# Two-layer GRU followed by a routed mixture-of-experts layer

A Trainium2 kernel in raw Bass, and a series of changes to it. Each change is traced through the code, then its result is given.

The kernel walks one unrolled list of slots; in each slot layer 0 runs step `s` and layer 1 runs step `s - LAG`, with 16 steps to a chunk and two alternating semaphore sets per layer. PE adds the recurrent products into `r_sums[l]` (banks 0 and 1) and `sums[l]` (banks 2 and 3), VectorE transposes and scans them, ScalarE applies Tanh, and the pool engine prepares halves and copies state. While a chunk runs, ScalarE places the biases and PE the input projections of the next chunk in the other half of `sums[l]`. The work of each `Mixture` (router, shared units and eight experts in banks 4 to 6) is placed by `add` into half-slots between the recurrent instructions. Order between engines comes from semaphore waits only: chiefly the step semaphores of `sets`, and for a mixture the counts that `add` assigns and `mixture_at` waits for.

## The inputs

The reference program's inputs, by name, type and shape:

~~~text
x: float32 [2, 1024, 256]
cond_1024: float32 [2, 256]
L0_cond_W_in: float32 [256, 256]
L0_cond_b_in: float32 [256]
L0_cond_Wih0: float32 [768, 256]
L0_cond_Whh0: float32 [768, 256]
L0_cond_bih0: float32 [768]
L0_cond_bhh0: float32 [768]
L0_cond_Wih1: float32 [768, 256]
L0_cond_Whh1: float32 [768, 256]
L0_cond_bih1: float32 [768]
L0_cond_bhh1: float32 [768]
L0_cond_W_out: float32 [256, 256]
L0_cond_b_out: float32 [256]
L0_cond_W_gate: float32 [256, 256]
L0_cond_b_gate: float32 [256]
L1_cond_router_W: float32 [512, 8]
L1_cond_router_bias: float32 [8]
L1_cond_w1: float32 [256, 512]
L1_cond_w3: float32 [256, 512]
L1_cond_w2: float32 [512, 256]
L1_cond_W1e: float32 [8, 256, 256]
L1_cond_W2e: float32 [8, 256, 256]
~~~

## The kernel

This version passes the check below. Parts that the changes do not touch are left out, as marked.

~~~python
from contextlib import ExitStack
import concourse.bass as bass
from concourse import mybir
from concourse.alu_op_type import AluOpType as ALU
ACT = mybir.ActivationFunctionType
AX = mybir.AxisListType
F32 = mybir.dt.float32
P = 128
B, T, D = 2, 1024, 256
KT = D // P
NQ = 4
U = D // NQ
UB = U // 32
NGATE = 4
CH = 16
ROWS = CH * B
GROUPS = 6 * [8 * CH] + [7 * CH, 5 * CH, 4 * CH]
LAG = CH + 3
SHORT = 56 * CH
BIAS_STEPS = {1: 2, 2: 3}
ELT = 4
ROW = 2 + UB * ELT
STEP = B * ROW
HS, E, HE = 512, 8, 256
TB = 512
TG = max(GROUPS) * B
SH = HS // P
UNITS = [("s", i) for i in range(SH)] + [("e", i) for i in range(E)]
def places_biases(t):
    return CH <= t < T - CH
def r_first(l, t):
    s = t + LAG * l
    return s % CH not in ((0, 4, 8, 12) if s >= SHORT else (4, 12))
def projection_pieces(l):
    return {4: 0, 12: 1} if l == 0 else {0: 0, 1: 1}
def mixing_pieces():
    free = [s for s in range(1, GROUPS[0]) if s % CH > 2]
    pieces = [(i, q, kt) for i in range(KT, KT * B * T // TB) for q in range(2) for kt in range(KT)]
    return dict(zip(free, pieces))
class Mixture:
    def __init__(self, first, steps, window):
        self.first, self.end, self.steps, self.window = first, first + steps, steps, window
        self.begin = self.end + LAG + 5
        self.sparse = window >= GROUPS[0]
        self.pieces = range(2 if steps > 5 * CH else 1)
        self.y_done = f"y{KT - 1}{self.pieces[-1]}"
        self.ops = {k: [] for k in ("pe", "act", "dve")}
        self.when, self.value, self.engine, self.signals = {}, {}, {}, {}
    def transfer(self, name, after, took):
        self.when[name], self.engine[name], self.value[name] = self.when[after] + took, "spread", 32
        self.signals[name] = after
    def add(self, engine, name, waits, issue, beside=False, even=False):
        last = self.ops[engine][-1][0] if self.ops[engine] else -1
        gap = lambda w: 2 if engine == "pe" and self.engine[w] != "pe" else 0 if engine != "pe" and self.engine[w] == "pe" else 1
        h = max([self.when[w] + gap(w) for w in waits] + [last + (0 if beside else 1)])
        while self.busy(engine, h) or even and self.sparse and h % 2:
            h += 1
        assert h < 2 * self.window, (name, h)
        done_before = [n for n, e in self.engine.items() if e == engine and self.half(n) == h // self.window]
        self.when[name], self.engine[name], self.value[name] = h, engine, len(done_before) + 1
        self.ops[engine].append((h, name, waits, issue))
    def busy(self, engine, h):
        j, part = (h // 2 + self.begin) % CH, h % 2
        if engine == "pe":
            return j in projection_pieces(part ^ 1) or part == 1 and (self.sparse or self.window > 5 * CH and j % 8 != 6)
        if engine == "act":
            return ((j - LAG) if part else j) % CH in BIAS_STEPS or self.sparse and part == 1
        return (j, part) in ((13, 0), (1, 1), (2, 1))
    def half(self, name):
        return self.when[self.signals.get(name, name)] // self.window
    def total(self, engine, half):
        return sum(1 for n, e in self.engine.items() if e == engine and self.half(n) == half)
    def past_half(self, engine, half):
        mine = [o for o in self.ops[engine] if o[0] // self.window == half]
        late = [k for k, o in enumerate(mine) if any(self.half(w) != half for w in o[2])]
        if late or half == 0:
            k = max(late, default=0)
            return half, k + 1, mine[k][0]
        before = [o for o in self.ops[engine] if o[0] // self.window == half - 1]
        return half - 1, len(before), before[-1][0]
    def past_slot(self, half):
        return max(max(self.past_half(k, half)[2] for k in self.ops), half * self.window) // 2
def gru_moe_kernel(nc, a, out):
    with ExitStack() as ctx:
        def sb(name, *shape):
            return ctx.enter_context(nc.sbuf_tensor(name, list(shape), F32))
        def sem(name):
            return ctx.enter_context(nc.semaphore(name))
        w_in = sb("w_in", P, KT, D)
        w_x = [sb(f"w_x{l}", P, KT, NQ, 3 * U) for l in range(2)]
        w_h = [sb(f"w_h{l}", P, KT, NQ, 3 * U) for l in range(2)]
        biases = [sb(f"biases{l}", P, NGATE * U) for l in range(2)]
        w_out = sb("w_out", P, KT, D)
        w_gate = sb("w_gate", P, KT, D)
# ... lines 95 to 123 left out
        NB = TG // 32
# ... lines 125 to 138 left out
        comb = sb("comb", 32, NB, 32)
        comb_t = sb("comb_t", P, TG)
        c_all = sb("c_all", P, E, TG)
        act_t = [sb(f"act_t{i}", P, KT, TG) for i in range(2)]
        mid = sb("mid", P, 2, TG)
        hid = [sb(f"hid{i}", P, KT, TG) for i in range(2)]
        weights = nc.dram_tensor("weights", (E, TG), F32, kind="Internal").ap()
        banks = [ctx.enter_context(nc.psum_tensor(f"bank{i}", [P, 512], F32)) for i in range(8)]
        r_sums = [[banks[l][:, p * U:(p + 1) * U] for p in range(2)] for l in range(2)]
        sums = [[banks[2 + l][:, p * NGATE * U:(p + 1) * NGATE * U] for p in range(2)] for l in range(2)]
        acc = banks[4][:, :].rearrange("p (m n) -> p m n", m=KT)
        ups = [banks[5 + i][:, :].rearrange("p (m n) -> p m n", n=TG) for i in range(2)]
        n_scan = [banks[l][:, 2 * U:2 * U + 3 * B * UB] for l in range(2)]
        n_first = [banks[7][:, 3 * ROWS * UB * l:3 * ROWS * UB * (l + 1)].rearrange("p (r b e) -> p r b e", b=UB, e=3) for l in range(2)]
        s_ld = sem("s_ld")
        s_xld = [sem(f"s_xld{i}") for i in range(B * T // TB)]
        s_bld = sem("s_bld")
        s_wld = [sem(f"s_wld{l}") for l in range(2)]
        s_mld = sem("s_mld")
        s_set = sem("s_set")
        s_bias = sem("s_bias")
        s_zero = sem("s_zero")
        s_mps = sem("s_mps")
        s_cps = sem("s_cps")
        s_mix = sem("s_mix")
# ... lines 164 to 169 left out
        KINDS = ("r", "pe", "turn", "for_n", "n", "for_h", "h", "pool", "bias", "x", "xn", "go")
        sets = [[{k: sem(f"s_{k}{l}_{p}") for k in KINDS} for p in range(2)] for l in range(2)]
        m_sets = [{k: sem(f"m_{k}_{p}") for k in ("pe", "dve", "act", "spread", "out", "go")} for p in range(2)]
        def numbers(semaphores):
            nums = [s.num for s in semaphores.values()]
            assert nums == list(range(nums[0], nums[0] + len(nums)))
            return range(nums[0], nums[0] + len(nums))
        first_loads = [(w_in, "w_in"), (b_in, "b_in"), (cond, "cond"), (w_gate, "w_gate"), (b_gate, "b_gate"), (w_r, "w_r")]
        gru_loads = [[(w_x[l], f"w_x{l}"), (w_h[l], f"w_h{l}")] for l in range(2)]
        late_loads = [(w_out, "w_out"), (w_1, "w_1"), (w_3, "w_3"), (w_2, "w_2"), (w_1e, "w_1e"), (w_2e, "w_2e"),
                      (b_out, "b_out"), (b_r, "b_r")]
        NTB = B * T // TB
        def load_x(sp, nb):
            sp.dma_start(x_t[:, :, nb * TB:(nb + 1) * TB], a["x_t"][:, :, nb * TB:(nb + 1) * TB]).then_inc(s_xld[nb], 16)
        def own_rows(j):
            return slice(B * j, B * j + B)
        def cell_part(ap, e):
            return ap.rearrange("p (r x) -> p r x", x=ROW)[:, :, 2 + e::ELT]
        def step_rows(l, j):
            return cells[l][:, j * STEP:(j + 1) * STEP]
        def step_cells(l, j, first=2):
            return cells[l][:, j * STEP + first:(j + 1) * STEP - 2 + first]
        def held(l):
            return cell_part(cells[l][:], 1).rearrange("p r k -> p k r")
        def state_tile(l, j, kt):
            return held(l)[:, kt, 0:B * (j + 1)]
        def schedule(s0, n):
            for s in range(s0, s0 + n):
                yield s, (s if s < T else None), (s - LAG if 0 <= s - LAG < T else None)
        def by_columns(pe, ps, w, x, start, stop):
            for g in range(NQ):
                strip = slice(32 * g, 32 * g + 32)
                mm = pe.matmul(ps[strip], w[:, strip], x, start=start, stop=stop, tile_position=(0, 32 * g),
                               skip_group_check=True)
            return mm
        def feature_tile(w, m):
            return w[:, m * P:(m + 1) * P]
        def mix_input(pe, i, q, kt):
            nb, m = divmod(i, KT)
            if q == kt == 0:
                if m == 0:
                    pe.wait_ge(s_xld[nb], 16)
                if i >= 3:
                    pe.wait_ge(s_mix, B * (i - 2))
            at = TB // 2 * q
            mm = by_columns(pe, banks[4 + i % 3][:, at:at + TB // 2], feature_tile(w_in[:, kt], m),
                            x_t[:, kt, nb * TB + at:nb * TB + at + TB // 2], q == kt == 0, kt == KT - 1)
            if q == 1 and kt == KT - 1:
                mm.then_inc(s_mps, 1)
        def place_biases(pe, l):
            for p in range(2):
                for g in range(NQ):
                    strip = slice(32 * g, 32 * g + 32)
                    pe.matmul(sums[l][p][strip], ones[:, :], w_b[l][:, g, :], start=p == 0, stop=False,
                              tile_position=(0, 32 * g), skip_group_check=True)
                    mm = pe.matmul(r_sums[l][p][strip], ones[:, :], w_b[l][:, g, 2 * U:3 * U], start=p == 0, stop=False,
                                   tile_position=(0, 32 * g), skip_group_check=True)
            mm.then_inc(s_bps, 1)
        def project_all(pe, l, p, kt):
            for g in range(NQ):
                mm = pe.matmul(sums[l][p][32 * g:32 * g + 32, U:], stage[l][:, kt, :], w_x[l][:, kt, g, :],
                               start=False, stop=False, tile_position=(0, 32 * g), skip_group_check=True)
            return mm
        def recur(pe, l, t):
            p, j = t // CH % 2, t % CH
            s = sets[l][p]
            if j:
                pe.wait_ge(s["h"], j)
            elif t >= CH:
                pe.wait_ge(sets[l][1 - p]["h"], CH)
            if j == 0:
                pe.wait_ge(sets[l][1 - p]["xn"], 1)
            if j == CH - 1 and (l == 0 or t < T - 1):
                pe.wait_ge(s["go"], 1)
            if r_first(l, t):
                for kt in range(KT):
                    for g in range(NQ):
                        mm = pe.matmul(r_sums[l][p][32 * g:32 * g + B * (j + 1)], state_tile(l, j, kt), w_h[l][:, kt, g, 2 * U:],
                                       start=False, stop=False, tile_position=(0, 32 * g), skip_group_check=True)
                mm.then_inc(s["r"], 1)
            if j in BIAS_STEPS.values() and places_biases(t):
                pe.wait_ge(s["bias"], [*BIAS_STEPS.values()].index(j) + 1)
            width = 2 * U if r_first(l, t) else 3 * U
            for kt in range(KT):
                for g in range(NQ):
                    mm = pe.matmul(sums[l][p][32 * g:32 * g + B * (j + 1), 0:width], state_tile(l, j, kt), w_h[l][:, kt, g, 0:width],
                                   start=False, stop=False, tile_position=(0, 32 * g), skip_group_check=True)
            mm.then_inc(s["pe"], 1)
        def project_at(pe, l, s, staged):
            kt = projection_pieces(l)[s % CH]
            p = s // CH % 2
            t = s if l == 0 else s - 1 - LAG
            if kt == 0:
                pe.wait_ge(sets[0][p]["pool"], staged)
                if l == 1 and s // CH == 1:
                    pe.wait_ge(s_wld[1], 16 * len(gru_loads[1]))
                if t >= CH:
                    pe.wait_ge(sets[l][p]["bias"], len(BIAS_STEPS))
            if t >= 0:
                pe.wait_ge(sets[l][p]["turn"], 2 * (t % CH) + 2)
            mm = project_all(pe, l, 1 - p, kt)
            if kt == KT - 1:
                mm.then_inc(sets[l][p]["x"], 1)
        def pe_slots(pe, s0, n, base):
            for s, t0, t1 in schedule(s0, n):
                j = s % CH
                if t0 is not None:
                    recur(pe, 0, t0)
                if s in MIXING:
                    mix_input(pe, *MIXING[s])
                if j in projection_pieces(1) and CH <= s < T + CH:
                    project_at(pe, 1, s, 1)
                mixture_at(pe, "pe", s, 0, base)
                if t1 is not None:
                    recur(pe, 1, t1)
                if j in projection_pieces(0) and s < T - CH:
                    project_at(pe, 0, s, 2)
                mixture_at(pe, "pe", s, 1, base)
        def blocks(ap):
            return ap.rearrange("p (b i) -> p b i", i=32)
        def take_r(v, l, p):
            v.tensor_copy(r_sums[l][p], sums[l][p][:, 2 * U:3 * U])
        def take_n(v, l, p):
            v.transpose(n_second[l][p][:, :, :, 2].rearrange("p i b -> p b i"),
                        blocks(sums[l][p][:, 3 * U:])).then_inc(sets[l][1 - p]["xn"], 1)
        def dve_turn_r(v, l, t):
            p, j = t // CH % 2, t % CH
            s = sets[l][p]
            if r_first(l, t):
                v.wait_ge(s["r"], sum(r_first(l, i) for i in range(t - j, t + 1)))
                at = r_sums[l][p]
            else:
                v.wait_ge(s["pe"], j + 1)
                at = sums[l][p][:, 2 * U:3 * U]
            if j == CH - 1 and t < T - 1:
                v.wait_ge(s["go"], 1)
            v.transpose(r_pre[l][:].rearrange("p i b -> p b i"), blocks(at)).then_inc(s["turn"], 1)
        def dve_turn_nz(v, l, t):
            p, j = t // CH % 2, t % CH
            s = sets[l][p]
            v.wait_ge(s["pe"], j + 1)
            if j == 0:
                v.wait_ge(sets[l][1 - p]["xn"], 1)
            v.transpose(n_first[l][:, :, :, 2].rearrange("p i b -> p b i"), blocks(sums[l][p][:, 0:U])).then_inc(s["for_n"], 1)
            v.transpose(z_pre[l][:].rearrange("p i b -> p b i"), blocks(sums[l][p][:, U:2 * U])).then_inc(s["turn"], 1)
        def dve_n(v, l, t):
            p, j = t // CH % 2, t % CH
            s = sets[l][p]
            own = own_rows(j)
            v.wait_ge(s["for_n"], 2 * (j + 1))
            v.tensor_tensor_scan(n_scan[l], n_first[l][:, own].rearrange("p i b e -> p (i b e)"),
                                 n_second[l][p][:, own].rearrange("p i b e -> p (i b e)"), 0.0, ALU.mult, ALU.add)\
                .then_inc(s["n"], 1)
        def dve_h(v, l, t):
            p, j = t // CH % 2, t % CH
            s = sets[l][p]
            v.wait_ge(s["for_h"], 2 * (j + 1))
            if j == CH // 2:
                v.wait_ge(s["pool"], 1)
            v.tensor_tensor_scan(step_cells(l, (j + 1) % CH, 0), factors[l][:, 2:], step_cells(l, j), 0.0, ALU.mult, ALU.add)\
                .then_inc(s["h"], 1)
        def dve_slots(v, s0, n, base):
            for s, t0, t1 in schedule(s0, n):
                c, j = divmod(s, CH)
                p = c % 2
                if t0 is not None and r_first(0, t0):
                    dve_turn_r(v, 0, t0)
                if 0 <= s - 1 - LAG < T:
                    dve_h(v, 1, s - 1 - LAG)
                if t0 is not None and not r_first(0, t0):
                    dve_turn_r(v, 0, t0)
                if t0 is not None:
                    dve_turn_nz(v, 0, t0)
                    if j == 13 and t0 < T - CH:
                        v.wait_ge(sets[0][p]["x"], 1)
                        take_r(v, 0, 1 - p)
                    dve_n(v, 0, t0)
                    if j == 13 and t0 < T - CH:
                        take_n(v, 0, 1 - p)
                mixture_at(v, "dve", s, 0, base)
                if t0 is not None:
                    dve_h(v, 0, t0)
                if t1 is not None:
                    dve_turn_r(v, 1, t1)
                    dve_turn_nz(v, 1, t1)
                if CH <= s < T + CH and j == 1:
                    v.wait_ge(sets[1][p]["x"], 1)
                    take_r(v, 1, 1 - p)
                if t1 is not None:
                    dve_n(v, 1, t1)
                if CH <= s < T + CH and j == 2:
                    take_n(v, 1, 1 - p)
                mixture_at(v, "dve", s, 1, base)
        def act_r(act, l, t):
            p, j = t // CH % 2, t % CH
            s = sets[l][p]
            own = own_rows(j)
            act.wait_ge(s["turn"], 2 * j + 1)
            if j == CH - 1 and t < T - 1:
                act.wait_ge(s["go"], 1)
            act.activation(n_second[l][p][:, own, :, 0], r_pre[l][:, own], ACT.Tanh, scale=0.5).then_inc(s["for_n"], 1)
        def act_zn(act, l, t):
            p, j = t // CH % 2, t % CH
            s = sets[l][p]
            act.wait_ge(s["turn"], 2 * j + 2)
            act.activation(cell_part(factors[l][:], 2), z_pre[l][:, own_rows(j)], ACT.Tanh, scale=0.5)
            act.wait_ge(s["n"], j + 1)
            n = n_scan[l].rearrange("p (i b e) -> p i b e", i=B, e=3)[:, :, :, 2:]
            to = step_rows(l, j).rearrange("p (i x) -> p i x", x=ROW)[:, :, 2:].rearrange("p i (b e) -> p i b e", e=ELT)[:, :, :, 0::2]
            act.activation(to, n.to_broadcast([P, B, UB, 2]), ACT.Tanh).then_inc(s["for_h"], 1)
            if j in BIAS_STEPS and places_biases(t):
                half = slice(2 * U * (j - 1), 2 * U * j)
                act.activation(sums[l][1 - p][:, half], biases[l][:, half], ACT.Identity).then_inc(s["bias"], 1)
        def mixed_tanh(act, i, b):
            nb, m = divmod(i, KT)
            if b == 0:
                act.wait_ge(s_mps, i + 1)
            act.activation(mixed[:, m, nb * TB + b:(nb + 1) * TB:B], banks[4 + i % 3][:, b::B], ACT.Tanh,
                           bias=in_bias[:, m, b:b + 1]).then_inc(s_mix, 1)
        def act_slots(act, s0, n, base):
            for s, t0, t1 in schedule(s0, n):
                done = MIXING[s - 1][0] if s - 1 in MIXING and MIXING[s - 1][1:] == (1, KT - 1) else None
                if t0 is not None:
                    act_r(act, 0, t0)
                if t0 is not None:
                    act_zn(act, 0, t0)
                if done is not None:
                    mixed_tanh(act, done, 0)
                mixture_at(act, "act", s, 0, base)
                if t1 is not None:
                    act_r(act, 1, t1)
                    act_zn(act, 1, t1)
                if done is not None:
                    mixed_tanh(act, done, 1)
                mixture_at(act, "act", s, 1, base)
        def pool_await(pool, l, t):
            p, j = t // CH % 2, t % CH
            if j:
                pool.wait_ge(sets[l][p]["h"], j)
            elif t:
                pool.wait_ge(sets[l][1 - p]["go"], 1)
                pool.wait_ge(sets[l][1 - p]["h"], CH)
        def pool_half(pool, l, t):
            p, j = t // CH % 2, t % CH
            pool.tensor_scalar(cell_part(step_rows(l, j), 3), cell_part(step_rows(l, j), 1), 0.5, None, ALU.mult)\
                .then_inc(sets[l][p]["for_h"], 1)
        HALF = ROWS // 2
        def copy_first(pool, to, l):
            pool.tensor_copy(to[:, :, 0:HALF], held(l)[:, :, B:HALF + B])
        def copy_second(pool, to, l, done):
            pool.tensor_copy(to[:, :, HALF:ROWS - B], held(l)[:, :, HALF + B:])
            pool.tensor_copy(to[:, :, ROWS - B:], held(l)[:, :, 0:B]).then_inc(done, 1)
        def gate_history(pool, mix, piece, done):
            kt, b = divmod(piece, B)
            rows = hist[:, kt, ROWS + mix.first * B + b:ROWS + mix.end * B:B]
            gated = pool.tensor_scalar(rows, rows, gate1[:, kt, b:b + 1], None, ALU.mult)
            if piece == KT * B - 1:
                gated.then_inc(done, 1)
        def pool_slots(pool, s0, n, base):
            for s, t0, t1 in schedule(s0, n):
# ... lines 430 to 434 left out
                if t0 is not None:
                    if j:
                        pool_await(pool, 0, t0)
                    pool_half(pool, 0, t0)
                    if j == CH // 2:
                        copy_first(pool, stage[1][:], 0)
                    if j == 0:
                        if c % (TB // ROWS) == TB // ROWS - 1 and c < T // CH - 1:
                            pool.wait_ge(s_mix, B * KT * ((c + 1) * ROWS // TB + 1))
                        pool.tensor_copy(stage[0][:], mixed[:, :, bass.ds(base + (c + 1) * ROWS, ROWS)])\
                            .then_inc(sets[0][p]["pool"], 1)
                if t1 is not None:
                    pool_await(pool, 1, t1)
                    pool_half(pool, 1, t1)
                    if t1 % CH == CH // 2:
# ... lines 450 to 454 left out
                    for mix in mixtures:
                        if 0 <= t1 - mix.end < KT * B:
                            done = sets[1][mix.end // CH % 2]["pool"]
                            if t1 == mix.end:
                                pool.wait_ge(done, 1)
                            gate_history(pool, mix, t1 - mix.end, done)
                if s == T + LAG:
                    pool.wait_ge(sets[1][1]["h"], CH)
                    copy_second(pool, hist[:, :, T * B:T * B + ROWS], 1, s_hist)
                    pool.wait_ge(s_hist, 1)
                    for piece in range(KT * B):
                        gate_history(pool, mixtures[-1], piece, s_hist)
        def sp_slots(sp, s0, n, base):
            for s, t0, t1 in schedule(s0, n):
# ... lines 469 to 492 left out
                if m == mix.when["comb_t"] // 2:
                    wait_for(sp, mix, "comb_t")
                    sp.dma_start(weights[:, 0:n], comb_t[0:E, 0:n]).then_inc(spread, 16)
                if m == mix.when["comb_t"] // 2 + 1:
                    sp.wait_ge(spread, 16)
                    sp.dma_start(c_all[:, :, 0:n], weights[:, 0:n].partition_broadcast(P)).then_inc(spread, 16)
                if m == mix.when[mix.y_done] // 2:
                    wait_for(sp, mix, mix.y_done)
# ... lines 501 to 503 left out
        def in_window(s):
            for mix in mixtures:
                if mix.begin <= s < mix.begin + mix.window:
                    return mix
        def before(mix):
            return mixtures[mixtures.index(mix) - 1]
        def wait_for(eng, mix, name):
            eng.wait_ge(m_sets[mix.half(name)][mix.engine[name]], mix.value[name])
        def mixture_at(eng, engine, s, part, base):
            mix = in_window(s)
            if mix is None:
                return
            h = (s - mix.begin) * 2 + part
            for at, name, waits, issue in mix.ops[engine]:
                if at != h:
                    continue
                for w in waits:
                    wait_for(eng, mix, w)
                half = h // mix.window
                if name == "out00" and mix is mixtures[0]:
                    eng.wait_ge(s_mld, 16 * len(late_loads))
                    eng.wait_ge(s_mix, B * NTB * KT)
                if name == "out00" and mix is not mixtures[0]:
                    eng.wait_ge(m_sets[1]["dve"], before(mix).value[before(mix).y_done])
                if name == "out00":
                    eng.wait_ge(sets[1][mix.end // CH % 2]["pool"] if mix is not mixtures[-1] else s_hist, 2)
                if mix.value[name] == mix.total(engine, half) and not (mix is mixtures[-1] and half == 1):
                    eng.wait_ge(m_sets[half]["go"], 1)
                issue(eng, mix.first * B).then_inc(m_sets[half][engine], 1)
        def product(ps, w, x, start, stop):
            if ps.shape[0] < P:
                return lambda pe, col: pe.matmul(ps, w, x, start=start, stop=stop, skip_group_check=True)
            return lambda pe, col: by_columns(pe, ps, w, x, start, stop)
        TILES = dict(x2=x2, y=y, mid=mid, score_th=score_th, scores=scores, comb_t=comb_t, c_all=c_all)
        BLOCKS = dict(by_tok=by_tok, top=top, rest=rest, equal=equal, lead=lead, mask=mask, sel=sel, denom=denom, big=big,
                      recip=recip, tie=tie, comb=comb)
        def views(n):
            cut = {k: t[..., 0:n] for k, t in TILES.items()}
            cut.update((k, t[:, :, 0:n // 32] if k == "by_tok" else t[:, 0:n // 32]) for k, t in BLOCKS.items())
            cut.update(acc=acc[:, :, 0:n], ups=[t[:, :, 0:n] for t in ups], act_t=[t[:, :, 0:n] for t in act_t], hid=[t[:, :, 0:n] for t in hid])
            return cut
        def plan(mix, x2, y, mid, score_th, scores, comb_t, c_all, by_tok, top, rest, equal, lead, mask, sel, denom, big, recip,
                 tie, comb, acc, ups, act_t, hid):
            TG = mix.steps * B
            TH, NB = TG // len(mix.pieces), TG // 32
            LAST = mix.pieces[-1]
            def tokens(q):
                return slice(TH * q, TH * q + TH)
            for m in range(KT):
                for kt in range(KT):
                    mix.add("pe", f"out{m}{kt}", (), lambda pe, col, m=m, kt=kt: by_columns(
                        pe, ups[0][:, m], feature_tile(w_out[:, kt], m), hist[:, kt, bass.ds(col + ROWS, TG)], m == kt == 0, kt == KT - 1))
            for m in range(KT):
                for q in mix.pieces:
                    mix.add("dve", f"x2{m}{q}", (f"out{KT - 1}{KT - 1}",), lambda v, col, m=m, q=q: v.scalar_tensor_tensor(
                        x2[:, m, tokens(q)], ups[0][:, m, tokens(q)], b_out[:, m:m + 1],
                        x_t[:, m, bass.ds(col + TH * q, TH)], ALU.add, ALU.add), even=True)
            for kt in range(KT):
                mix.add("pe", f"route{kt}", (f"x2{KT - 1}{LAST}",), product(ups[1][0:E, 0], w_r[:, kt], x2[:, kt], kt == 0, kt == KT - 1))
            for b in range(B):
                mix.add("act", f"score{b}", (f"route{KT - 1}",), lambda act, col, b=b: act.activation(
                    score_th[:, b::B], ups[1][0:E, 0, b::B], ACT.Tanh, bias=r_bias[:, b:b + 1], scale=0.5))
            def up(u):
                kind, i = UNITS[u]
                free = () if u == 0 else ("score1",) if u == 1 else (f"act{u - 2}_{KT - 1}{LAST}" if UNITS[u - 2][0] == "e" else f"hid{u - 2}_{LAST}",)
                for h in range(2):
                    for kt in range(KT):
                        if kind == "s":
                            w = feature_tile((w_1, w_3)[h][:, kt], i)
                        else:
                            w = feature_tile(w_1e[:, i, kt], h)
                        mix.add("pe", f"up{u}_{h}{kt}", free if h == kt == 0 else (),
                                product(ups[u % 2][:, h], w, x2[:, kt], h == kt == 0, kt == KT - 1))
            def nonlinear(u):
                kind, i = UNITS[u]
                bank, done = ups[u % 2], f"up{u}_{1}{KT - 1}"
                read = () if u < 2 or kind == "e" and mix is mixtures[-1] else (last_hid(u - 2),)
                if kind == "s":
                    for q in mix.pieces:
                        mix.add("act", f"act{u}_{q}", (done,) + read, lambda act, col, q=q: act.activation(
                            act_t[u % 2][:, 0, tokens(q)], bank[:, 0, tokens(q)], ACT.Tanh, scale=0.5))
                    for q in mix.pieces:
                        mix.add("dve", f"mid{u}_{q}", (f"act{u}_{LAST}",), lambda v, col, q=q: v.scalar_tensor_tensor(
                            mid[:, u % 2, tokens(q)], act_t[u % 2][:, 0, tokens(q)], 1.0, bank[:, 0, tokens(q)], ALU.add, ALU.mult))
                    freed = () if u < 2 else (f"down{u - 2}",)
                    for q in mix.pieces:
                        mix.add("dve", f"hid{u}_{q}", (f"mid{u}_{q}",) + freed, lambda v, col, q=q: v.scalar_tensor_tensor(
                            hid[u % 2][:, 0, tokens(q)], mid[:, u % 2, tokens(q)], 0.5, bank[:, 1, tokens(q)], ALU.mult, ALU.mult))
                else:
                    for m in range(KT) if LAST else (slice(0, KT),):
                        for q in mix.pieces:
                            mix.add("act", f"act{u}_{m if LAST else KT - 1}{q}", (done,) + read, lambda act, col, m=m, q=q: act.activation(
                                acted(u, m)[..., tokens(q)], bank[:, m, tokens(q)], ACT.Gelu))
            def acted(u, m):
                if mix is not mixtures[-1]:
                    return act_t[u % 2][:, m]
                return mixed[:, m, TG * (u - SH):TG * (u - SH + 1)]
            def last_hid(u):
                return f"hid{u}_{LAST}" if UNITS[u][0] == "s" else f"hid{u}_{KT - 1}{LAST}"
            def weigh(u):
                kind, i = UNITS[u]
                if kind == "e":
                    for m in range(KT):
                        for q in mix.pieces:
                            mix.add("dve", f"hid{u}_{m}{q}", (f"act{u}_{m if LAST else KT - 1}{q}", f"down{u - 2}") + (("spread",) if i == m == q == 0 else ()),
                                    lambda v, col, m=m, q=q: v.tensor_tensor(hid[u % 2][:, m, tokens(q)], acted(u, m)[:, tokens(q)],
                                                                             c_all[:, i, tokens(q)], ALU.mult), even=u < len(UNITS) - 2)
            def down(u):
                kind, i = UNITS[u]
                tiles = [w_2[:, i]] if kind == "s" else [w_2e[:, i, kt] for kt in range(KT)]
                for k, w in enumerate(tiles):
                    for m in range(KT):
                        last = k == len(tiles) - 1 and m == KT - 1
                        name = f"down{u}" if last else f"down{u}_{k}{m}"
                        mix.add("pe", name, (last_hid(u),) if k == m == 0 else (),
                                product(acc[:, m], feature_tile(w, m), hid[u % 2][:, k], u == k == m == 0, u == len(UNITS) - 1 and last))
            per_expert = [32, NB, E]
            biased = by_tok[:, 1, :, 0:E]
            in_order = order[:].unsqueeze(1).to_broadcast(per_expert)
            each = lambda t: t[:].unsqueeze(2).to_broadcast(per_expert)
            flat = lambda t: t.rearrange("p n e -> p (n e)")
            def leader(k, after, values, chosen):
                return [
                    (f"top{k}", after, lambda v, col: v.tensor_reduce(top[:], values, AX.X, ALU.max)),
                    (f"equal{k}", f"top{k}", lambda v, col: v.tensor_tensor(equal[:], values, each(top), ALU.is_equal)),
                    (f"place{k}", f"equal{k}", lambda v, col: v.tensor_tensor(equal[:], equal[:], in_order, ALU.mult)),
                    (f"lead{k}", f"place{k}", lambda v, col: v.tensor_reduce(lead[:], equal[:], AX.X, ALU.max)),
                    (f"chosen{k}", f"lead{k}", lambda v, col: v.tensor_tensor(chosen[:], equal[:], each(lead), ALU.is_equal)),
                ]
            ROUTE = [
                ("s", "score1", lambda v, col: v.tensor_scalar(scores[0:E, 0], score_th[:], 0.5, 0.5, ALU.mult, ALU.add)),
                ("s_bias", "s", lambda v, col: v.tensor_scalar(scores[0:E, 1], scores[0:E, 0], b_r[:, 0:1], None, ALU.add)),
                ("tok0", "s", lambda v, col: v.transpose(flat(by_tok[:, 0]), scores[:, 0])),
# ... lines 637 to 653 left out
            def route(n):
                for name, after, issue in ROUTE[:n]:
                    mix.add("dve", name, (after,), issue)
                del ROUTE[:n]
# ... lines 658 to 694 left out
        MIXING = mixing_pieces()
        END = mixtures[-1].begin + mixtures[-1].window
        def run(eng, slots_of):
            slots_of(eng, 0, END, 0)
        block = ctx.enter_context(nc.Block())
        NSET = 9
# ... lines 701 to 719 left out
        def _(pe):
            pe.wait_ge(s_ld, 16 * len(first_loads))
            for m in range(KT):
                for kt in range(KT):
# ... lines 724 to 736 left out
            pe.wait_ge(s_bsb, 1)
            pe.wait_ge(s_wld[0], 16 * len(gru_loads[0]))
            pe.wait_ge(s_stg, 1)
            for kt in range(KT):
# ... lines 741 to 744 left out
        def _(v):
# ... lines 746 to 757 left out
            last.then_inc(s_set, 1)
            v.wait_ge(s_ld, 16 * len(first_loads))
            v.tensor_scalar(b_gate_half[:], b_gate[:], 0.5, None, ALU.mult)
            for b in range(B):
# ... lines 762 to 770 left out
            v.wait_ge(s_gate, KT + 1)
            v.tensor_scalar(gate1[:], gate_th[:], 0.5, 1.5, ALU.mult, ALU.add).then_inc(s_bias, 1)
            for l in range(2):
                v.wait_ge(s_bps, l + 1)
                v.tensor_copy(biases[l][:], sums[l][0]).then_inc(s_bsb, 1)
            v.wait_ge(s_x0, 1)
            take_r(v, 0, 0)
# ... lines 778 to 780 left out
        def _(act):
            act.wait_ge(s_bias, 1)
            act.wait_ge(s_cps, 1)
            for m in range(KT):
                act.activation(gate_th[:, m, :], banks[0][:, B * m:B * m + B], ACT.Tanh, bias=b_gate_half[:, m:m + 1], scale=0.5)\
                   .then_inc(s_gate, 1)
            act.activation(r_bias[:], banks[1][0:E, 0:B], ACT.Identity, scale=0.5).then_inc(s_gate, 1)
            for i in range(KT):
                for b in range(B):
                    mixed_tanh(act, i, b)
            act.wait_ge(s_gate, KT + 1)
            run(act, act_slots)
        @block.gpsimd
        def _(pool):
            pool.memset(cells[1][:], 0.0).then_inc(s_zero, 1)
            pool.wait_ge(s_zero, 1)
            pool.wait_ge(s_set, NSET)
            pool.wait_ge(s_mix, B * KT)
            pool.tensor_copy(stage[0][:], mixed[:, :, 0:ROWS]).then_inc(s_stg, 1)
            pool.wait_ge(s_bias, 2)
            pool.wait_ge(s_x0, 1)
            run(pool, pool_slots)
def _gate_columns(w, order):
    import numpy as np
    g = w.reshape((3, NQ, U) + w.shape[1:])
    g = np.stack([g[i] for i in order], axis=1)
    return np.moveaxis(g.reshape((NQ, 3 * U) + w.shape[1:]), (0, 1), (-2, -1))
def _state_rows(w):
    return w.reshape((NQ, UB, 32) + w.shape[1:]).swapaxes(1, 2).reshape((P, KT) + w.shape[1:])
def _rows(w):
    return w.reshape((-1, P) + w.shape[1:]).swapaxes(0, 1)
def kernel(**inputs):
# ... lines 813 to 816 left out
    R, Z, N = 0, 1, 2
# ... lines 818 to 837 left out
    a = {k: nc.dram_tensor(f"in_{k}", v.shape, F32, kind="ExternalInput").ap() for k, v in arrays.items()}
    out = nc.dram_tensor("out_y", (P, KT, T * B), F32, kind="ExternalOutput").ap()
# ... lines 840 to 844 left out
~~~

## The check

Each version is built for the chip and then run in the instruction-level simulator with its race detector on. The run must end, and the outputs must be finite and agree with the reference within bounds. A version can fail by a data race (a PSUM bank conflict among them), a semaphore race, a deadlock, NaN or inf, wrong values, a read of memory that it has not written, or a refusal by the build. The simulator fills memory that was never written with NaN and refuses most reads of bytes that still belong to an earlier tile.

## Change 1, to the kernel above

~~~diff
--- before.py
+++ after.py
@@ -590,10 +590,10 @@
                         mix.add("dve", f"hid{u}_{q}", (f"mid{u}_{q}",) + freed, lambda v, col, q=q: v.scalar_tensor_tensor(
                             hid[u % 2][:, 0, tokens(q)], mid[:, u % 2, tokens(q)], 0.5, bank[:, 1, tokens(q)], ALU.mult, ALU.mult))
                 else:
-                    for m in range(KT) if LAST else (slice(0, KT),):
+                    for m in range(KT):
                         for q in mix.pieces:
-                            mix.add("act", f"act{u}_{m if LAST else KT - 1}{q}", (done,) + read, lambda act, col, m=m, q=q: act.activation(
-                                acted(u, m)[..., tokens(q)], bank[:, m, tokens(q)], ACT.Gelu))
+                            mix.add("act", f"act{u}_{m}{q}", (done,) + read, lambda act, col, m=m, q=q: act.activation(
+                                acted(u, m)[:, tokens(q)], bank[:, m, tokens(q)], ACT.Gelu))
             def acted(u, m):
                 if mix is not mixtures[-1]:
                     return act_t[u % 2][:, m]
@@ -605,7 +605,7 @@
                 if kind == "e":
                     for m in range(KT):
                         for q in mix.pieces:
-                            mix.add("dve", f"hid{u}_{m}{q}", (f"act{u}_{m if LAST else KT - 1}{q}", f"down{u - 2}") + (("spread",) if i == m == q == 0 else ()),
+                            mix.add("dve", f"hid{u}_{m}{q}", (f"act{u}_{m}{q}", f"down{u - 2}") + (("spread",) if i == m == q == 0 else ()),
                                     lambda v, col, m=m, q=q: v.tensor_tensor(hid[u % 2][:, m, tokens(q)], acted(u, m)[:, tokens(q)],
                                                                              c_all[:, i, tokens(q)], ALU.mult), even=u < len(UNITS) - 2)
             def down(u):
~~~

It issues the expert Gelu separately for each feature tile in every mixture, where one-piece mixtures used a single call for both tiles, and each `hid` waits for its own tile. Two things are to be checked: whether the `act` name that `up` waits for marks the last read of `ups[u % 2]`, and whether the added ScalarE operations fit within `2 * self.window`.

In a one-piece mixture `LAST` is 0, so each expert now has `act{u}_00` and `act{u}_10`, in that order on ScalarE. `up` waits for `act{u - 2}_{KT - 1}{LAST}`, which reads `act{u - 2}_10`. ScalarE's queue is strict FIFO (the Trainium skill's TensorE page), so that count also covers `act{u - 2}_00`. An expert's `hid` reads `acted(u, m)` and `c_all` and never the bank. The awaited name is therefore the bank's last read, and each `hid{u}_{m}0` waits for the call that wrote its own tile. The overwrite of `act_t[u % 2]` still waits for `last_hid(u - 2)`, VectorE's last `hid` of that unit.

ScalarE's printed operations in such a mixture become 2 scores, 4 Tanh and 16 Gelu, 22 in all. PE has 4 `out`, 2 `route`, 48 `up` and 40 `down`, 94 in all, so an expert costs eight PE half-slots against two on ScalarE. PE works through the other bank of `ups` before it returns to the one that the second Gelu reads. PE, whose list is unchanged and over four times as long, mainly sets the length held against `2 * self.window`.

Verdict: it passes the check.

Result: the version passed the check.

## Change 2, to the kernel above

~~~diff
--- before.py
+++ after.py
@@ -17,7 +17,6 @@
 GROUPS = 6 * [8 * CH] + [7 * CH, 5 * CH, 4 * CH]
 LAG = CH + 3
 SHORT = 56 * CH
-BIAS_STEPS = {1: 2, 2: 3}
 ELT = 4
 ROW = 2 + UB * ELT
 STEP = B * ROW
@@ -64,7 +63,7 @@
         if engine == "pe":
             return j in projection_pieces(part ^ 1) or part == 1 and (self.sparse or self.window > 5 * CH and j % 8 != 6)
         if engine == "act":
-            return ((j - LAG) if part else j) % CH in BIAS_STEPS or self.sparse and part == 1
+            return ((j - LAG) if part else j) % CH == 2 or self.sparse and part == 1
         return (j, part) in ((13, 0), (1, 1), (2, 1))
     def half(self, name):
         return self.when[self.signals.get(name, name)] // self.window
@@ -247,8 +246,8 @@
                         mm = pe.matmul(r_sums[l][p][32 * g:32 * g + B * (j + 1)], state_tile(l, j, kt), w_h[l][:, kt, g, 2 * U:],
                                        start=False, stop=False, tile_position=(0, 32 * g), skip_group_check=True)
                 mm.then_inc(s["r"], 1)
-            if j in BIAS_STEPS.values() and places_biases(t):
-                pe.wait_ge(s["bias"], [*BIAS_STEPS.values()].index(j) + 1)
+            if j == 3 and places_biases(t):
+                pe.wait_ge(s["bias"], 1)
             width = 2 * U if r_first(l, t) else 3 * U
             for kt in range(KT):
                 for g in range(NQ):
@@ -264,7 +263,7 @@
                 if l == 1 and s // CH == 1:
                     pe.wait_ge(s_wld[1], 16 * len(gru_loads[1]))
                 if t >= CH:
-                    pe.wait_ge(sets[l][p]["bias"], len(BIAS_STEPS))
+                    pe.wait_ge(sets[l][p]["bias"], 1)
             if t >= 0:
                 pe.wait_ge(sets[l][p]["turn"], 2 * (t % CH) + 2)
             mm = project_all(pe, l, 1 - p, kt)
@@ -377,9 +376,8 @@
             n = n_scan[l].rearrange("p (i b e) -> p i b e", i=B, e=3)[:, :, :, 2:]
             to = step_rows(l, j).rearrange("p (i x) -> p i x", x=ROW)[:, :, 2:].rearrange("p i (b e) -> p i b e", e=ELT)[:, :, :, 0::2]
             act.activation(to, n.to_broadcast([P, B, UB, 2]), ACT.Tanh).then_inc(s["for_h"], 1)
-            if j in BIAS_STEPS and places_biases(t):
-                half = slice(2 * U * (j - 1), 2 * U * j)
-                act.activation(sums[l][1 - p][:, half], biases[l][:, half], ACT.Identity).then_inc(s["bias"], 1)
+            if j == 2 and places_biases(t):
+                act.activation(sums[l][1 - p], biases[l][:], ACT.Identity).then_inc(s["bias"], 1)
         def mixed_tanh(act, i, b):
             nb, m = divmod(i, KT)
             if b == 0:
@@ -565,7 +563,7 @@
                     score_th[:, b::B], ups[1][0:E, 0, b::B], ACT.Tanh, bias=r_bias[:, b:b + 1], scale=0.5))
             def up(u):
                 kind, i = UNITS[u]
-                free = () if u == 0 else ("score1",) if u == 1 else (f"act{u - 2}_{KT - 1}{LAST}" if UNITS[u - 2][0] == "e" else f"hid{u - 2}_{LAST}",)
+                free = () if u == 0 else ("score1",) if u == 1 else (f"act{u - 2}_1" if UNITS[u - 2][0] == "e" else f"hid{u - 2}_{LAST}",)
                 for h in range(2):
                     for kt in range(KT):
                         if kind == "s":
@@ -579,11 +577,10 @@
                 bank, done = ups[u % 2], f"up{u}_{1}{KT - 1}"
                 read = () if u < 2 or kind == "e" and mix is mixtures[-1] else (last_hid(u - 2),)
                 if kind == "s":
+                    mix.add("act", f"act{u}", (done,) + read, lambda act, col: act.activation(
+                        act_t[u % 2][:, 0], bank[:, 0], ACT.Tanh, scale=0.5))
                     for q in mix.pieces:
-                        mix.add("act", f"act{u}_{q}", (done,) + read, lambda act, col, q=q: act.activation(
-                            act_t[u % 2][:, 0, tokens(q)], bank[:, 0, tokens(q)], ACT.Tanh, scale=0.5))
-                    for q in mix.pieces:
-                        mix.add("dve", f"mid{u}_{q}", (f"act{u}_{LAST}",), lambda v, col, q=q: v.scalar_tensor_tensor(
+                        mix.add("dve", f"mid{u}_{q}", (f"act{u}",), lambda v, col, q=q: v.scalar_tensor_tensor(
                             mid[:, u % 2, tokens(q)], act_t[u % 2][:, 0, tokens(q)], 1.0, bank[:, 0, tokens(q)], ALU.add, ALU.mult))
                     freed = () if u < 2 else (f"down{u - 2}",)
                     for q in mix.pieces:
@@ -591,9 +588,8 @@
                             hid[u % 2][:, 0, tokens(q)], mid[:, u % 2, tokens(q)], 0.5, bank[:, 1, tokens(q)], ALU.mult, ALU.mult))
                 else:
                     for m in range(KT) if LAST else (slice(0, KT),):
-                        for q in mix.pieces:
-                            mix.add("act", f"act{u}_{m if LAST else KT - 1}{q}", (done,) + read, lambda act, col, m=m, q=q: act.activation(
-                                acted(u, m)[..., tokens(q)], bank[:, m, tokens(q)], ACT.Gelu))
+                        mix.add("act", f"act{u}_{m if LAST else KT - 1}", (done,) + read, lambda act, col, m=m: act.activation(
+                            acted(u, m), bank[:, m], ACT.Gelu))
             def acted(u, m):
                 if mix is not mixtures[-1]:
                     return act_t[u % 2][:, m]
@@ -605,7 +601,7 @@
                 if kind == "e":
                     for m in range(KT):
                         for q in mix.pieces:
-                            mix.add("dve", f"hid{u}_{m}{q}", (f"act{u}_{m if LAST else KT - 1}{q}", f"down{u - 2}") + (("spread",) if i == m == q == 0 else ()),
+                            mix.add("dve", f"hid{u}_{m}{q}", (f"act{u}_{m if LAST else KT - 1}", f"down{u - 2}") + (("spread",) if i == m == q == 0 else ()),
                                     lambda v, col, m=m, q=q: v.tensor_tensor(hid[u % 2][:, m, tokens(q)], acted(u, m)[:, tokens(q)],
                                                                              c_all[:, i, tokens(q)], ALU.mult), even=u < len(UNITS) - 2)
             def down(u):
~~~

It merges the two ScalarE bias writes per chunk into one at step 2, and the per-piece `act` calls of the mixture into whole-tile calls. Two things are to be checked: whether the write to `sums[l][1 - p]` overlaps no PE or VectorE access to that bank, and whether the `act` names awaited in `up`, `mid` and `weigh` cover all they depend on.

At `j == 2` the write to `sums[l][1 - p]`, in bank `2 + l`, follows `act.wait_ge(s["turn"], 2 * j + 2)`. The sixth `turn` is `dve_turn_nz`'s last transpose, which waited for `pe` 3, so step 2's matmuls and transposes have ended. Step 3's `recur` first fills `r_sums[l]` in bank `l`, since `r_first` holds there for both layers, and waits for `bias` 1 before it touches `sums[l][p]`. VectorE's next read of that bank waits for step 3's `pe`. `project_at` comes at steps 4 and 12 for layer 0, 12 and 13 for layer 1, and its first piece waits for `bias` 1. One increment meets waits of one, and the bank belongs to ScalarE during the write.

`act{u}` reads every token of `bank[:, 0]`, and both `mid` pieces wait for it. An expert has `act{u}_0` and `act{u}_1` with two pieces, and a lone `act{u}_1` over `slice(0, KT)` with one. In either form `act{u - 2}_1`, awaited by `up`, is the bank's last read. `weigh` waits for the call that wrote tile `m` for all tokens.

Verdict: it passes the check.

Result: the version passed the check.

## Change 3, on top of change 2

~~~diff
--- before.py
+++ after.py
@@ -64,7 +64,7 @@
             return j in projection_pieces(part ^ 1) or part == 1 and (self.sparse or self.window > 5 * CH and j % 8 != 6)
         if engine == "act":
             return ((j - LAG) if part else j) % CH == 2 or self.sparse and part == 1
-        return (j, part) in ((13, 0), (1, 1), (2, 1))
+        return (j, part) in ((13, 0), (1, 1), (2, 1)) or self.sparse and (j, part) == (14, 0)
     def half(self, name):
         return self.when[self.signals.get(name, name)] // self.window
     def total(self, engine, half):
@@ -147,7 +147,8 @@
         sums = [[banks[2 + l][:, p * NGATE * U:(p + 1) * NGATE * U] for p in range(2)] for l in range(2)]
         acc = banks[4][:, :].rearrange("p (m n) -> p m n", m=KT)
         ups = [banks[5 + i][:, :].rearrange("p (m n) -> p m n", n=TG) for i in range(2)]
-        n_scan = [banks[l][:, 2 * U:2 * U + 3 * B * UB] for l in range(2)]
+        SCAN = 2 * 3 * ROWS * UB
+        n_scan = [banks[7][:, SCAN + 3 * B * UB * l:SCAN + 3 * B * UB * (l + 1)] for l in range(2)]
         n_first = [banks[7][:, 3 * ROWS * UB * l:3 * ROWS * UB * (l + 1)].rearrange("p (r b e) -> p r b e", b=UB, e=3) for l in range(2)]
         s_ld = sem("s_ld")
         s_xld = [sem(f"s_xld{i}") for i in range(B * T // TB)]
@@ -339,11 +340,11 @@
                     dve_turn_r(v, 0, t0)
                 if t0 is not None:
                     dve_turn_nz(v, 0, t0)
+                    dve_n(v, 0, t0)
                     if j == 13 and t0 < T - CH:
                         v.wait_ge(sets[0][p]["x"], 1)
                         take_r(v, 0, 1 - p)
-                    dve_n(v, 0, t0)
-                    if j == 13 and t0 < T - CH:
+                    if j == 14 and t0 < T - CH:
                         take_n(v, 0, 1 - p)
                 mixture_at(v, "dve", s, 0, base)
                 if t0 is not None:
@@ -351,11 +352,11 @@
                 if t1 is not None:
                     dve_turn_r(v, 1, t1)
                     dve_turn_nz(v, 1, t1)
+                if t1 is not None:
+                    dve_n(v, 1, t1)
                 if CH <= s < T + CH and j == 1:
                     v.wait_ge(sets[1][p]["x"], 1)
                     take_r(v, 1, 1 - p)
-                if t1 is not None:
-                    dve_n(v, 1, t1)
                 if CH <= s < T + CH and j == 2:
                     take_n(v, 1, 1 - p)
                 mixture_at(v, "dve", s, 1, base)
~~~

It moves `n_scan` to bank 7, puts `take_r` after `dve_n`, and delays layer 0's `take_n` to step 14, a slot now reserved in sparse mixtures. Two things are to be checked: whether VectorE leaves bank 7 alone while ScalarE reads `n_scan` there, and whether `take_n` reads `sums[0][1 - p]` while PE is not writing that bank.

`n_scan` takes columns 384 to 407 of bank 7, behind both layers' `n_first` at 0 to 383. ScalarE's Tanh reads `n_scan[0]` after `s["n"]` and then raises `for_h`. Between `dve_n(v, 0, t0)` and `dve_h(v, 0, t0)` VectorE's PSUM accesses are banks 2 and 0 (`take_r`, `take_n`) and the mixture's banks 4 to 6. `dve_h` waits for `for_h` at `2 * (j + 1)`, one from ScalarE and one from the pool per step, so layer 1's transpose into bank 7 stands behind that Tanh. After `dve_n(v, 1, t1)` come banks 3 and 1, the mixture and at most a `dve_turn_r` from bank 0; then layer 1's `dve_h` waits ahead of `dve_turn_nz(v, 0, t0)`. VectorE is strict FIFO, so bank 7 is left alone during both reads.

At step 14 `dve_turn_nz` has waited for `pe` 15, which ends that step's matmuls into bank 2, and step 12's projection was awaited as `x` in step 13. PE's next write there, step 15's `recur`, waits for `h` 15, raised by the `dve_h` queued behind `take_n`.

Verdict: it passes the check.

Result: the version passed the check.

## Change 4, on top of change 3

~~~diff
--- before.py
+++ after.py
@@ -147,8 +147,7 @@
         sums = [[banks[2 + l][:, p * NGATE * U:(p + 1) * NGATE * U] for p in range(2)] for l in range(2)]
         acc = banks[4][:, :].rearrange("p (m n) -> p m n", m=KT)
         ups = [banks[5 + i][:, :].rearrange("p (m n) -> p m n", n=TG) for i in range(2)]
-        SCAN = 2 * 3 * ROWS * UB
-        n_scan = [banks[7][:, SCAN + 3 * B * UB * l:SCAN + 3 * B * UB * (l + 1)] for l in range(2)]
+        n_scan = [banks[l][:, 2 * U:2 * U + 3 * B * UB] for l in range(2)]
         n_first = [banks[7][:, 3 * ROWS * UB * l:3 * ROWS * UB * (l + 1)].rearrange("p (r b e) -> p r b e", b=UB, e=3) for l in range(2)]
         s_ld = sem("s_ld")
         s_xld = [sem(f"s_xld{i}") for i in range(B * T // TB)]
~~~

It moves `n_scan` from bank 7 back to `banks[l]`, beside `r_sums[l]`, and keeps `take_r` after `dve_n`. Two things are to be checked: whether PE's writes to `r_sums[l]` are ordered against the scan's write of `n_scan[l]` in that bank, and whether `take_r` writes `banks[l]` only when ScalarE is not reading `n_scan[l]`.

`r_sums[l]` fills columns 0 to 127 of `banks[l]`, and `n_scan[l]` columns 128 to 139 of the same bank. `recur` writes `r_sums[l][p]` ahead of its `pe` increment, and `dve_turn_nz` waits for `pe` at `j + 1` before `dve_n` scans. The next `recur` waits for `h`, whose `dve_h` follows the scan and waits for ScalarE's `for_h`. PE is ordered against the scan and the Tanh.

At step 13 of the first chunk `dve_n(v, 0, t0)` raises `n` to 14. ScalarE passes `act.wait_ge(s["n"], j + 1)` and its Tanh reads `n_scan[0]` in bank 0. VectorE goes on: `x` is 1 from PE's projection, and `take_r(v, 0, 1 - p)` copies into `r_sums[0][1]`, columns 64 to 127 of bank 0. `x` tells nothing of this Tanh; the VectorE wait that covers this Tanh is `dve_h`'s `for_h`, queued behind the copy. A VectorE write and a ScalarE read of one bank stand unordered.

Layer 1's `take_r` has the same fault, first behind a `dve_n` in slot 33; layer 0 meets it in slot 13.

Verdict: it fails with a data race.

Result: the version failed with a data race.

~~~text
PsumBankConflict: PSUM bank conflict (core 0): Activation READ(bank0) and the earlier DVE WRITE(bank0) both use PSUM bank 0, partitions 0-31, and nothing orders them: the earlier instruction is DVE instruction #110 and engine Activation is only synchronized with DVE instructions through #109. Two engines may not access one 2048-byte PSUM bank within the same 32-partition quadrant at the same time, reads included and whether or not their bytes overlap (here partitions 0-127 on DVE and 0-127 on Activation): the bank is one single-ported RAM per partition and the hardware does not arbitrate. On trn2 the NEFF runs to completion and NRT reports TRAINIUM_NC_ERROR_TYPE_PSUM_COLLISION (NRT_EXEC_COMPLETED_WITH_ERR, code 1004), a colliding read can return corrupted data and a colliding Activation or DVE write is mostly dropped; measured for every pairing of a PE write, an Activation read or write and a DVE read or write in one block, clean across quadrants and across banks. Order the two with a semaphore wait, or put them on different banks. (neuron-cc's scheduler fences such pairs, in a pass concourse does not run; Tile serializes the accesses to each PSUM bank.)
[cut]
~~~
